# A change to a kernel

A Trainium2 kernel in raw Bass for eight cores. Each change is traced through the code before it is run; then its result is given, and at the end why.

## The inputs

From the reference program:

~~~python
kernel_name = 'mk_recurrent_d1_jaxref_4096_94b1a7'
def setup_inputs(seed: int = 0):
    np.random.seed(seed)
    _w = jnp.asarray
    def _L0_attn_setup():
        import jax, jax.numpy as jnp
        import numpy as np
        N_HEADS = 32
        N_KV_HEADS = 16
        N_EMBD = 4096
        HEAD_DIM = N_EMBD // N_HEADS
        GROUPS = N_HEADS // N_KV_HEADS
        KV_DIM = N_KV_HEADS * HEAD_DIM
        SCALE = 1.0 / np.sqrt(np.float32(N_HEADS))
        key = jax.random.key(seed)
        ks = jax.random.split(key, 4)
        B, T, C = (1, 2048, N_EMBD)
        s = 1.0 / np.sqrt(np.float32(C))
        return {'x': jax.random.normal(ks[0], (B, T, C), dtype=jnp.float32), 'Wq': jax.random.normal(ks[1], (C, C), dtype=jnp.float32) * s, 'bq': jnp.zeros((C,), dtype=jnp.float32), 'Wk': jax.random.normal(ks[2], (KV_DIM, C), dtype=jnp.float32) * s, 'bk': jnp.zeros((KV_DIM,), dtype=jnp.float32), 'Wv': jax.random.normal(ks[3], (KV_DIM, C), dtype=jnp.float32) * s, 'bv': jnp.zeros((KV_DIM,), dtype=jnp.float32)}
    _L0_attn_in = _L0_attn_setup()
    def _L0_ffn_setup():
        import jax, jax.numpy as jnp
        import numpy as np
        R = 16
        ALPHA = 32
        SCALING = ALPHA / R
        E = 8
        TOP_K = 2
        key = jax.random.key(seed)
        ks = jax.random.split(key, 5)
        B, S, D = (4, 2048, 4096)
        x = jax.random.normal(ks[0], (B, S, D), dtype=jnp.float32)
        base_W = jax.random.normal(ks[1], (D, D), dtype=jnp.float32) * 0.02
        router_W = jax.random.normal(ks[2], (E, D), dtype=jnp.float32) * 0.02
        lora_A = jax.random.normal(ks[3], (E, D, R), dtype=jnp.float32) * 0.02
        lora_B = jax.random.normal(ks[4], (E, R, D), dtype=jnp.float32) * 0.02
        return {'x': x, 'base_W': base_W, 'router_W': router_W, 'lora_A': lora_A, 'lora_B': lora_B}
    _L0_ffn_in = _L0_ffn_setup()
    _d = {
        "L0_attn_x": _L0_attn_in["x"],
        "L0_attn_Wq": _L0_attn_in["Wq"],
        "L0_attn_bq": _L0_attn_in["bq"],
        "L0_attn_Wk": _L0_attn_in["Wk"],
        "L0_attn_bk": _L0_attn_in["bk"],
        "L0_attn_Wv": _L0_attn_in["Wv"],
        "L0_attn_bv": _L0_attn_in["bv"],
        "L0_ffn_base_W": _L0_ffn_in["base_W"],
        "L0_ffn_router_W": _L0_ffn_in["router_W"],
        "L0_ffn_lora_A": _L0_ffn_in["lora_A"],
        "L0_ffn_lora_B": _L0_ffn_in["lora_B"],
    }
    _x0 = _d["L0_attn_x"]
    _d["L0_attn_x"] = jax.random.normal(jax.random.fold_in(jax.random.key(seed), 1), (4, 2048, 4096), dtype=_x0.dtype)
    del _x0
    return _d
~~~

## The kernel

This version passes the check below. Parts that the changes do not touch are left out, as marked.

~~~python
import numpy as np
import ml_dtypes
import concourse.bass as bass
import concourse.mybir as mybir
from concourse.bass_utils import run_bass_kernel_spmd
from contextlib import ExitStack
F32 = mybir.dt.float32
BF16 = mybir.dt.bfloat16
AF = mybir.ActivationFunctionType
ALU = mybir.AluOpType
AX = mybir.AxisListType
T = 2048
C = 4096
NCH = 32
NH = 8
SCALE = 1.0 / float(np.sqrt(np.float32(32)))
EPS = 1e-5
NEG = -1e30
G = 5
NHALF = NH * 48
NF = NH * 16
NSTEP = NH * 32
def step_of(s):
    return s // 32, 15 - (s % 32) // 2, s % 2
def halves_of(s):
    i, qb, _ = step_of(s)
    r = s % 32
    first = 48 * i + (2 * r if r < 16 else 16 + r)
    nk = 128 * (qb + 1)
    return [(first + h, k, min(nk, k + 1024)) for h, k in enumerate(range(0, nk, 1024))]
def step_of_half(n):
    r = n % 48
    return 32 * (n // 48) + (r // 2 if r < 32 else r - 16)
def max_no(s):
    return sum(3 if len(halves_of(r)) == 2 else 1 for r in range(s + 1))
def base_no(i, m):
    return 16 * i + 15 - m
def ts_order(i):
    return (0, 1, 2, 3) if i == 0 else (3, 2, 1, 0)
def kvq_no(tile):
    kind, i, ts = tile[0:3]
    at = ts_order(i).index(ts)
    if i == 0:
        return 4 * at + {"K": 0, "V": 1, "Q": 2}[kind] + (tile[3] if kind == "Q" else 0)
    return 16 * i + {"K": at, "V": 4 + at, "Q": 8 + 2 * at}[kind] + (tile[3] if kind == "Q" else 0)
def v_no(i, ts):
    return 4 * i + ts_order(i).index(ts)
def build_order():
    kvq = []
    for p in range(1, NH):
        tiles = [("K", p, ts) for ts in ts_order(p)] + [("V", p, ts) for ts in ts_order(p)]
        tiles += [("Q", p, ts, j) for ts in ts_order(p) for j in range(2)]
        kvq += [(t, k) for t in tiles for k in range(4)]
    base_at = {}
    for i in range(NH):
        for n in range(16):
            lead = 1 + (3 * n) // 15 if i < NH - 1 else 2
            base_at.setdefault(max(0, 32 * i + 2 * n - lead), []).append(("F", i, 15 - n))
    items, soon, late = [], [], []
    clock, vector_free, scalar_free, open_av = 0.0, 0.0, 0.0, []
    def put_ready(upto):
        nonlocal clock
        soon.sort()
        while soon and (soon[0][0] <= clock or (soon[0][1][0] == "O" and soon[0][1][1] <= upto)):
            it = soon.pop(0)[1]
            items.append(it)
            if it[0] == "O":
                clock += 0.06 * (step_of(it[1])[1] + 1)
    def put_piece(tile, k):
        nonlocal clock
        put_ready(-1)
        items.append(("P", tile, k))
        clock += 1.75
        late[:] = [(c - 1, it) for c, it in late]
        while late and late[0][0] <= 0:
            items.append(late.pop(0)[1])
        if tile[0] == "V" and k == 3:
            late.append((1, ("VT", tile[1], tile[2])))
    n = 8
    for tile, k in kvq[:n]:
        put_piece(tile, k)
    for i in range(NH):
        stop = min(64 * i + 42, len(kvq))
        weight = [1.0 + 1.2 * step_of(s)[1] / 16.0 for s in range(32 * i, 32 * i + 32)]
        base = sum(2 * len(base_at.get(s, [])) for s in range(32 * i, 32 * i + 32))
        total, placed = stop - n + base, 0
        for s in range(32 * i, 32 * i + 32):
            pieces = [(t, k) for t in base_at.get(s, []) for k in range(2)]
            target = round(total * sum(weight[:s % 32 + 1]) / sum(weight))
            i2, qb2, j2 = step_of(min(s + 2, NSTEP - 1))
            due = kvq.index((("Q", i2, qb2 // 4, j2), 3)) if i2 > 0 else 0
            while n < stop and (placed + len(pieces) < target or s % 32 == 31 or n <= due):
                pieces.append(kvq[n])
                n += 1
            placed += len(pieces)
            put_ready(s - 3)
            keys = 128 * (step_of(s)[1] + 1)
            both = len(halves_of(s)) == 2
            for h in range(len(halves_of(s))):
                items.append(("S", s, h))
            clock += keys / 2400.0
            vector_free = max(vector_free, clock) + 0.5 + keys / 960.0 + (0.3 if both else 0.0)
            scalar_free = max(scalar_free, vector_free)
            for h, (_, k0, k1) in enumerate(halves_of(s)):
                soon.append((scalar_free - 0.2, ("X", s, h)))
                scalar_free += 0.25 + (k1 - k0) / 960.0
            soon.append((scalar_free + 3.5, ("O", s)))
            for tile, k in pieces:
                put_piece(tile, k)
    clock += 1000.0
    put_ready(NSTEP)
    return items
def count_order(items):
    ends, bank, prev = {}, {}, {}
    last, holder = [-3, -2, 10 ** 6], [None, None, None]
    def begin(tile):
        b = last.index(min(last))
        bank[tile], prev[tile] = b, holder[b]
        last[b], holder[b] = 10 ** 6, tile
    def end(tile):
        ends[tile] = len(ends)
        last[bank[tile]] = ends[tile]
    for ts in range(4):
        for tile in [("K", 0, ts), ("V", 0, ts), ("Q", 0, ts, 0), ("Q", 0, ts, 1)]:
            begin(tile)
            end(tile)
    last[2] = -1
    for it in items:
        if it[0] == "P":
            if it[2] == 0:
                begin(it[1])
            if it[2] == (1 if it[1][0] == "F" else 3):
                end(it[1])
    return ends, bank, prev
def build_program():
    nc = bass.Bass("TRN2", target_bir_lowering=False)
    xb = nc.dram_tensor("xb", [4, 128, NCH, 512], F32, kind="ExternalInput")
    wkqv = nc.dram_tensor("wkqv", [33, 128, 4096], F32, kind="ExternalInput")
    wf = nc.dram_tensor("wf", [NH, 128, 8192], F32, kind="ExternalInput")
    lBi = nc.dram_tensor("lBi", [NH, 128, 256], F32, kind="ExternalInput")
    rti = nc.dram_tensor("rti", [128, 256], F32, kind="ExternalInput")
    bqi = nc.dram_tensor("bqi", [128, 16], F32, kind="ExternalInput")
    bki = nc.dram_tensor("bki", [128, 8], F32, kind="ExternalInput")
    bvi = nc.dram_tensor("bvi", [128, 8], F32, kind="ExternalInput")
    idbi = nc.dram_tensor("idbi", [128, 128], BF16, kind="ExternalInput")
    idfi = nc.dram_tensor("idfi", [8, 8], F32, kind="ExternalInput")
    maski = nc.dram_tensor("maski", [128, 128], BF16, kind="ExternalInput")
    xsel = nc.dram_tensor("xsel", [NH, T, 256], F32, kind="ExternalInput")
    out = nc.dram_tensor("out", [NH, T, 256], F32, kind="ExternalOutput")
    ORDER = build_order()
    ENDS, BANK, PREV = count_order(ORDER)
    with ExitStack() as stack:
        en = stack.enter_context
        xn = en(nc.sbuf_tensor("xn", [128, 4, NCH, 512], BF16))
        wr = [en(nc.sbuf_tensor("wr%d" % r, [128, 4096], BF16)) for r in range(2)]
        wfs = en(nc.sbuf_tensor("wfs", [128, 8192], BF16))
        kT = [en(nc.sbuf_tensor("kT%d" % r, [128, T], BF16)) for r in range(2)]
        vt = [en(nc.sbuf_tensor("vt%d" % r, [128, T], BF16)) for r in range(2)]
        qT = [en(nc.sbuf_tensor("qT%d" % j, [128, T], BF16)) for j in range(2)]
        pp = en(nc.sbuf_tensor("pp", [128, 6 * 1024], BF16))
        midgT = en(nc.sbuf_tensor("midgT", [128, T], BF16))
        gt = en(nc.sbuf_tensor("gt", [128, G * 256], F32))
        vT = en(nc.sbuf_tensor("vT", [128, 512], BF16))
        lB = en(nc.sbuf_tensor("lB", [128, 256], BF16))
        idb = en(nc.sbuf_tensor("idb", [128, 128], BF16))
        ones = en(nc.sbuf_tensor("ones", [128, 32], BF16))
        idf = en(nc.sbuf_tensor("idf", [8, 8], F32))
        maskn = en(nc.sbuf_tensor("maskn", [128, 128], BF16))
        bq = en(nc.sbuf_tensor("bq", [128, 16], F32))
        bk = en(nc.sbuf_tensor("bk", [128, 8], F32))
        bv = en(nc.sbuf_tensor("bv", [128, 8], F32))
        konst = en(nc.sbuf_tensor("konst", [128, 1], F32))
        negm = en(nc.sbuf_tensor("negm", [128, 12], F32))
        rsum = en(nc.sbuf_tensor("rsum", [128, 12], F32))
        rcp = en(nc.sbuf_tensor("rcp", [128, 4], F32))
# ... lines 176 to 182 left out
        lA = [kT[1], vt[1]]
        m32, v32, r32 = midgT.bitcast(F32)[:, 512:1024], gt[:, 0:512], gt[:, 512:1024]
        rb, mb = midgT[:, 0:512], midgT[:, 512:1024]
        lgT = pp.bitcast(F32)[0:8, 0:2048]
        lgn, l0 = gt[:, 0:128], gt[:, 128:256]
# ... lines 188 to 191 left out
        S = en(nc.psum_tensor("S", [128, 2048], F32))
        Ob = en(nc.psum_tensor("Ob", [128, 512], F32))
        pj = [en(nc.psum_tensor("pj%d" % b, [128, 512], F32)) for b in range(3)]
        Tb = pj[2]
        Tb16 = Tb.bitcast(BF16)
        sums, sqs = S[:, 1024:1536], S[:, 1536:2048]
        sem = {}
        for n in (["const_in", "cast_in", "konst_set", "sq_done", "sq_used", "p32_v", "p32_s", "mean_mm",
                   "ln_row", "ln_act", "xn_op", "lg_mm", "lg_ev", "gate_v", "gate_s", "mid_mm", "mid_done",
                   "pj_mm", "kvq_free", "s_mm", "masked", "max_done", "exp_done", "t_mm", "t_ev", "o_mm",
                   "sum_done", "rcp_done", "o_ev", "th_done", "g_done", "lb_in", "v_in", "t_in0", "t_in1", "t_in2"]
                  + ["xin%d" % n for n in range(16)]
                  + ["wr_in0", "wr_in1", "wf_in0", "wf_in1", "la_in0", "la_in1"]
                  + ["preset%d" % n for n in range(NH)]
                  + ["out_st%d" % n for n in range(G)]):
            sem[n] = en(nc.semaphore(n))
        def ring_no(tile):
            kind, i = tile[0], tile[1]
            if i == 0:
                return {"K": 0, "V": 1}[kind]
            return {"K": 4 * i - 2, "V": 4 * i - 1, "Q": 4 * i + (tile[3] if kind == "Q" else 0)}[kind]
        def av_ready(n):
            return sem["t_in%d" % (n % 3)], 16 * (n // 3 + 1)
        def block(ts):
            return slice(512 * ts, 512 * ts + 512)
        def tensor_program(E):
            def wait_bank(tile):
                old = PREV[tile]
                if old is not None and old[0] == "F":
                    E.wait_ge(sem["g_done"], base_no(old[1], old[2]) + 2)
                elif old is not None:
                    E.wait_ge(sem["kvq_free"], kvq_no(old) + 1)
            def proj_piece(tile, k):
                ts, dst = tile[2], pj[BANK[tile]]
                if tile[0] == "Q" and tile[1] == 0:
                    w, n = wfs[:, 4096 * tile[3]:4096 * (tile[3] + 1)], 0
                    insem = sem["wf_in%d" % tile[3]]
                else:
                    n = ring_no(tile) // 2
                    w, insem = wr[ring_no(tile) % 2], sem["wr_in%d" % (ring_no(tile) % 2)]
                if k == 0:
                    E.wait_ge(insem, 16 * (n + 1))
                    wait_bank(tile)
                for ch in range(8 * k, 8 * k + 8):
                    if tile == ("K", 0, ts) and ch % 4 == 0:
                        E.wait_ge(sem["xn_op"], 16 * ts + 2 * (ch // 4) + 2)
                    m = nc.tensor.matmul(dst[:, :], w[:, 128 * ch:128 * ch + 128], xn[:, ts, ch, :],
                                         start=(ch == 0), stop=(ch == NCH - 1))
                if k == 3:
                    m.then_inc(sem["pj_mm"], 1)
            def base_piece(tile, k):
                _, i, m = tile
                dst = pj[BANK[tile]][:, 0:256]
                E.wait_ge(sem["wf_in%d" % k], 16 * (i + 2))
                if k == 0:
                    wait_bank(tile)
                for ch in range(16 * k, 16 * k + 16):
                    nc.tensor.matmul(dst, xn[:, m // 4, ch, 128 * (m % 4):128 * (m % 4) + 128], wfs[:, 256 * ch:256 * ch + 256],
                                     start=(ch == 0), stop=False)
                if k == 1:
                    E.wait_ge(sem["lb_in"], 16 * (i + 1))
                    if i == 0 and m == 15:
                        E.wait_ge(sem["mid_done"], 4)
                    nc.tensor.matmul(dst, midgT[:, 128 * m:128 * m + 128], lB[:, :],
                                     start=False, stop=True).then_inc(sem["pj_mm"], 1)
            def statistics(ts, e):
                n = 8 * ts + e
                if ts > 0 and e == 0:
                    E.wait_ge(sem["ln_row"], 6 * (ts - 1) + 3)
                E.wait_ge(sem["xin%d" % (4 * ts + e // 2)], 16)
                for c in range(4):
                    nc.tensor.matmul(sums[32 * c:32 * c + 32, :], ones[:, :], xn[:, ts, 4 * e + c, :],
                                     start=(e == 0), stop=(e == 7))
                E.wait_ge(sem["sq_done"], n + 1)
                for c in range(4):
                    m = nc.tensor.matmul(sqs[32 * c:32 * c + 32, :], ones[:, :], sqb[n % 2][:, c, :],
                                         start=(e == 0), stop=(e == 7))
                m.then_inc(sem["sq_used"], 1)
            def means(ts):
                E.wait_ge(sem["p32_v"], ts + 1)
                E.wait_ge(sem["p32_s"], ts + 1)
                nc.tensor.matmul(sums, mean, p32[0], start=True, stop=True)
                nc.tensor.matmul(sqs, mean, p32[1], start=True, stop=True).then_inc(sem["mean_mm"], 1)
            def low_rank(ts):
                if ts == 2:
                    E.wait_ge(sem["ln_row"], 6 * 3 + 3)
                for ch in range(NCH):
                    if ts == 0 and ch % 16 == 0:
                        E.wait_ge(sem["la_in%d" % (ch // 16)], 16)
                    w = lA[ch // 16][:, 128 * (ch % 16):128 * (ch % 16) + 128]
                    m = nc.tensor.matmul(S[:, block(ts)], w, xn[:, ts, ch, :], start=(ch == 0), stop=(ch == NCH - 1))
                m.then_inc(sem["mid_mm"], 1)
            E.wait_ge(sem["konst_set"], 3)
# ... lines 285 to 287 left out
            for ts in range(4):
                for n, tile in enumerate([("K", 0, ts), ("V", 0, ts)]):
# ... lines 290 to 293 left out
                    if tile == ("K", 0, 3):
                        E.wait_ge(sem["cast_in"], 16)
                        for ch in range(NCH):
                            for t4 in range(4):
                                m = nc.tensor.matmul(Ob[32 * t4:32 * t4 + 8, :], rt[:, 8 * ch:8 * ch + 8], xn[:, t4, ch, :],
                                                     start=(ch == 0), stop=(ch == NCH - 1))
                        m.then_inc(sem["lg_mm"], 1)
                if ts == 3:
                    E.wait_ge(sem["lg_ev"], 4)
                    E.wait_ge(sem["const_in"], 16 * 6)
                    for tc in range(16):
                        m = nc.tensor.transpose(Tb[:, 8 * tc:8 * tc + 8], lgT[:, 128 * tc:128 * tc + 128], idf[:, :])
                    m.then_inc(sem["t_mm"], 1)
                for k in range(4):
                    proj_piece(("Q", 0, ts, 0), k)
                    if k == 0 and ts < 3:
                        means(ts + 1)
                for k in range(4):
                    proj_piece(("Q", 0, ts, 1), k)
                if ts == 3:
                    for r in range(2):
                        E.wait_ge(sem["gate_v"], 10)
                        E.wait_ge(sem["t_ev"], r + 1)
                        for b in range(8):
                            tc = 8 * r + b
                            m = nc.tensor.transpose(Tb16[:, 128 * b:128 * b + 128], wrep[:, 128 * tc:128 * tc + 128], idb[:, :])
                        m.then_inc(sem["t_mm"], 1)
                low_rank(ts)
            E.wait_ge(sem["t_ev"], 3)
            for it in ORDER:
                if it[0] == "P":
                    if it[1][0] == "F":
                        base_piece(it[1], it[2])
                    else:
                        proj_piece(it[1], it[2])
                elif it[0] == "S":
                    s, h = it[1], it[2]
                    i, qb, j = step_of(s)
                    n, k0, k1 = halves_of(s)[h]
                    if h == 0:
                        E.wait_ge(sem["kvq_free"], max(kvq_no(("K", i, t)) for t in range(qb // 4 + 1)) + 1)
                        E.wait_ge(sem["kvq_free"], kvq_no(("Q", i, qb // 4, j)) + 1)
                    if n < 2:
                        E.wait_ge(sem["mid_done"], 4)
# ... lines 338 to 345 left out
                elif it[0] == "O":
                    s = it[1]
                    i, qb, j = step_of(s)
                    E.wait_ge(sem["v_in"], 16 * max(v_no(i, t) + 1 for t in range(qb // 4 + 1)))
                    if s > 0:
                        E.wait_ge(sem["o_ev"], s)
# ... lines 352 to 358 left out
        def vector_program(E):
# ... lines 360 to 362 left out
            for ts in range(4):
# ... lines 364 to 372 left out
                E.wait_ge(sem["ln_row"], r0 + 3)
                nc.vector.tensor_scalar(v32, v32, 0.0, None, ALU.max).then_inc(sem["ln_row"], 1)
                E.wait_ge(sem["ln_act"], 2 * ts + 2)
                nc.vector.tensor_copy(rb, r32).then_inc(sem["ln_row"], 1)
                nc.vector.scalar_tensor_tensor(mb, m32, -1.0, r32, ALU.mult, ALU.mult).then_inc(sem["ln_row"], 1)
                E.wait_ge(sem["ln_row"], r0 + 6)
                for q in range(8):
# ... lines 380 to 384 left out
                    if ts == 0 and q == 0:
                        E.wait_ge(sem["const_in"], 16 * 6)
                        nc.vector.tensor_scalar(bq[:, :], bq[:, :], SCALE, None, ALU.mult).then_inc(sem["konst_set"], 1)
                        nc.vector.tensor_scalar(bv[:, :], bv[:, :], 0.5, None, ALU.mult).then_inc(sem["konst_set"], 1)
            E.wait_ge(sem["lg_mm"], 1)
            for t4 in range(4):
# ... lines 391 to 399 left out
            E.wait_ge(sem["gate_v"], 2)
            nc.vector.tensor_scalar(kp, l0, 0.0, None, ALU.is_ge).then_inc(sem["gate_v"], 1)
            E.wait_ge(sem["gate_v"], 3)
            nc.vector.scalar_tensor_tensor(kp, kp, NEG, l0, ALU.mult, ALU.add).then_inc(sem["gate_v"], 1)
# ... lines 404 to 421 left out
            for ts in range(4):
                E.wait_ge(sem["mid_mm"], ts + 1)
                nc.vector.tensor_mul(midgT[:, block(ts)], S[:, block(ts)], wbig[:, block(ts)]).then_inc(sem["mid_done"], 1)
            for it in ORDER:
                if it[0] == "S":
# ... lines 427 to 438 left out
                    nc.vector.tensor_reduce(negm[:, c + h:c + h + 1], row, AX.X, ALU.max,
                                            negate=True).then_inc(sem["max_done"], 1)
                    if both and h == 1:
                        E.wait_ge(sem["max_done"], max_no(s) - 1)
                        nc.vector.tensor_tensor(negm[:, c + 2:c + 3], negm[:, c:c + 1], negm[:, c + 1:c + 2],
                                                ALU.min).then_inc(sem["max_done"], 1)
                elif it[0] == "P" and it[1][0] == "F" and it[2] == 1:
                    _, i, m = it[1]
# ... lines 447 to 450 left out
                elif it[0] == "O":
# ... lines 452 to 455 left out
                    E.wait_ge(sem["exp_done"], halves_of(s)[-1][0] + 1)
                    if len(halves_of(s)) == 2:
                        nc.vector.tensor_add(rsum[:, c + 2:c + 3], rsum[:, c:c + 1],
                                             rsum[:, c + 1:c + 2]).then_inc(sem["sum_done"], 1)
# ... lines 460 to 468 left out
        def scalar_program(E):
            def evict(tile):
                kind, i, ts = tile[0:3]
                src = pj[BANK[tile]]
                E.wait_ge(sem["pj_mm"], ENDS[tile] + 1)
                if kind == "K":
                    if i >= 2:
                        E.wait_ge(sem["s_mm"], 48 * (i - 1))
                    nc.scalar.activation(kT[i % 2][:, block(ts)], src[:, :], AF.Identity,
                                         bias=bk[:, i:i + 1]).then_inc(sem["kvq_free"], 1)
                elif kind == "V":
                    if v_no(i, ts) > 0:
                        E.wait_ge(sem["v_in"], 16 * v_no(i, ts))
                    nc.scalar.activation(vT[:, :], src[:, :], AF.Identity, bias=bv[:, i:i + 1],
                                         scale=0.5).then_inc(sem["kvq_free"], 1)
                else:
                    j = tile[3]
                    if i >= 1:
                        reader = 32 * (i - 1) + 2 * (15 - 4 * ts) + j
                        E.wait_ge(sem["s_mm"], halves_of(reader)[-1][0] + 1)
                    n = 8 * j + i
                    nc.scalar.activation(qT[j][:, block(ts)], src[:, :], AF.Identity, bias=bq[:, n:n + 1],
                                         scale=SCALE).then_inc(sem["kvq_free"], 1)
            nc.scalar.preload_act_table_set("natural_log_exp_and_others")
            def squares(ts, e):
                n = 8 * ts + e
                E.wait_ge(sem["xin%d" % (n // 2)], 16)
                if n >= 2:
                    E.wait_ge(sem["sq_used"], n - 1)
                nc.scalar.activation(sqb[n % 2], xn[:, ts, 4 * e:4 * e + 4, :], AF.Square).then_inc(sem["sq_done"], 1)
            def partials(ts):
                E.wait_ge(sem["sq_used"], 8 * ts + 8)
                nc.scalar.activation(p32[1], sqs, AF.Identity).then_inc(sem["p32_s"], 1)
            def inverse_root(ts):
                E.wait_ge(sem["ln_row"], 6 * ts + 4)
                nc.scalar.activation(v32, v32, AF.Ln, bias=konst[:, 0:1]).then_inc(sem["ln_act"], 1)
                E.wait_ge(sem["ln_act"], 2 * ts + 1)
                nc.scalar.activation(r32, v32, AF.Exp, scale=-0.5).then_inc(sem["ln_act"], 1)
# ... lines 507 to 511 left out
            for ts in range(4):
                if ts < 3:
                    for e in range(5):
                        squares(ts + 1, e)
                else:
                    nc.scalar.preload_act_table_set("exp_and_others")
                if ts == 0:
# ... lines 519 to 524 left out
                evict(("V", 0, ts))
                if ts < 3:
                    inverse_root(ts + 1)
                else:
                    E.wait_ge(sem["gate_v"], 5)
                    nc.scalar.activation(ex, l0, AF.Exp).then_inc(sem["gate_s"], 1)
                    nc.scalar.activation(te, m2, AF.Exp).then_inc(sem["gate_s"], 1)
                evict(("Q", 0, ts, 0))
                evict(("Q", 0, ts, 1))
            E.dma_start(out[0, :, :], xsel[0, :, :]).then_inc(sem["preset0"], 16)
            for it in ORDER:
                if it[0] == "X":
                    s, h = it[1], it[2]
                    n, k0, k1 = halves_of(s)[h]
                    c = 3 * (s % 4)
                    if s % 32 == 16 and s // 32 + 1 < NH:
                        p = s // 32 + 1
                        E.dma_start(out[p, :, :], xsel[p, :, :]).then_inc(sem["preset%d" % p], 16)
                    E.wait_ge(sem["max_done"], max_no(s))
                    if n >= 3:
                        E.wait_ge(*av_ready(n - 3))
                    if s >= 4 and h == 0:
                        E.wait_ge(sem["o_ev"], s - 3)
                    top = c + 2 if len(halves_of(s)) == 2 else c
                    nc.scalar.activation(pt[n % 3][:, 0:k1 - k0], S[:, 1024 * (n % 2):1024 * (n % 2) + k1 - k0], AF.Exp,
                                         bias=negm[:, top:top + 1], scale=1.0,
                                         accum_out=rsum[:, c + h:c + h + 1]).then_inc(sem["exp_done"], 1)
                elif it[0] == "P" and it[1][0] == "F":
                    if it[2] == 1:
                        _, i, m = it[1]
                        f = base_no(i, m)
                        E.wait_ge(sem["pj_mm"], ENDS[it[1]] + 1)
                        if f >= G:
                            E.wait_ge(sem["out_st%d" % (f % G)], 16 * (f // G))
                        nc.scalar.activation(gslot[f % G], pj[BANK[it[1]]][:, 0:256], AF.Tanh,
                                             scale=0.5).then_inc(sem["th_done"], 1)
                elif it[0] == "P" and it[2] == 3:
                    evict(it[1])
        def gpsimd_program(E):
            def load_ring(n, group):
                E.dma_start(wr[n % 2][:, :], wkqv[group, :, :]).then_inc(sem["wr_in%d" % (n % 2)], 16)
            def load_base(i):
                for h in range(2):
                    E.dma_start(wfs[:, 4096 * h:4096 * h + 4096],
                                wf[i, :, 4096 * h:4096 * h + 4096]).then_inc(sem["wf_in%d" % h], 16)
                E.dma_start(lB[:, :], lBi[i, :, :]).then_inc(sem["lb_in"], 16)
            def load_x(ts):
                for q in range(4):
                    E.dma_start(xn[:, ts, 8 * q:8 * q + 8, :],
                                xb[ts, :, 8 * q:8 * q + 8, :]).then_inc(sem["xin%d" % (4 * ts + q)], 16)
            load_x(0)
            load_ring(0, 0)
            load_ring(1, 8)
            load_x(1)
            for j in range(2):
                E.dma_start(wfs[:, 4096 * j:4096 * j + 4096],
                            wkqv[16 + 8 * j, :, :]).then_inc(sem["wf_in%d" % j], 16)
            for h in range(2):
                E.dma_start(lA[h][:, :], wkqv[32, :, 2048 * h:2048 * h + 2048]).then_inc(sem["la_in%d" % h], 16)
            E.dma_start(rt, rti[:, :]).then_inc(sem["cast_in"], 16)
            load_x(2)
            load_x(3)
            E.wait_ge(sem["pj_mm"], ENDS[("K", 0, 3)] + 1)
            load_ring(2, 1)
            E.wait_ge(sem["pj_mm"], ENDS[("V", 0, 3)] + 1)
            load_ring(3, 9)
            E.wait_ge(sem["pj_mm"], ENDS[("Q", 0, 3, 1)] + 1)
            load_base(0)
            for it in ORDER:
                if it[0] == "P" and it[2] == 3:
                    tile = it[1]
                    i = tile[1]
                    nxt = {("K", i, 0): ring_no(("Q", i, 0, 0)), ("V", i, 0): ring_no(("Q", i, 0, 1)),
                           ("Q", i, 0, 0): 4 * i + 2, ("Q", i, 0, 1): 4 * i + 3}.get(tile)
                    if nxt is None or nxt > 4 * (NH - 1) + 1:
                        continue
                    group = {("K", i, 0): 16 + i, ("V", i, 0): 24 + i,
                             ("Q", i, 0, 0): i + 1, ("Q", i, 0, 1): 9 + i}[tile]
                    E.wait_ge(sem["pj_mm"], ENDS[tile] + 1)
                    load_ring(nxt, group)
                elif it[0] == "P" and it[1][0] == "F" and it[1][2] == 0 and it[2] == 1 and it[1][1] < NH - 1:
                    E.wait_ge(sem["pj_mm"], ENDS[it[1]] + 1)
                    load_base(it[1][1] + 1)
                elif it[0] == "O" and it[1] % 2 == 1:
                    s = it[1]
                    i, qb, _ = step_of(s)
                    f = base_no(i, qb)
                    if qb == 15:
                        E.wait_ge(sem["preset%d" % i], 16)
                    E.wait_ge(sem["o_ev"], s + 1)
                    E.dma_start(out[i, 128 * qb:128 * qb + 128, :], gslot[f % G],
                                accum_op=ALU.add).then_inc(sem["out_st%d" % (f % G)], 16)
            for n in range(G):
                E.wait_ge(sem["out_st%d" % n], 16 * len(range(n, NF, G)))
        def sync_program(E):
            for dst, src in [(idb, idbi), (maskn, maski), (idf, idfi), (bq, bqi), (bk, bki), (bv, bvi)]:
                E.dma_start(dst[:, :], src[:, :]).then_inc(sem["const_in"], 16)
            def transpose_v(i, ts):
                E.wait_ge(sem["kvq_free"], kvq_no(("V", i, ts)) + 1)
                if i >= 2:
                    E.wait_ge(sem["o_mm"], 32 * (i - 1))
                E.dma_start_transpose(vt[i % 2][:, block(ts)].rearrange("p (b d) -> p b d", d=128),
                                      vT[:, :]).then_inc(sem["v_in"], 16)
            for ts in range(4):
                transpose_v(0, ts)
            for it in ORDER:
                if it[0] == "VT":
                    transpose_v(it[1], it[2])
                elif it[0] == "X":
                    n, k0, k1 = halves_of(it[1])[it[2]]
                    E.wait_ge(sem["exp_done"], n + 1)
# ... lines 636 to 639 left out
        with nc.Block() as block_:
            @block_.tensor
            def _(E):
                tensor_program(E)
            @block_.vector
            def _(E):
                vector_program(E)
            @block_.scalar
            def _(E):
                scalar_program(E)
            @block_.gpsimd
            def _(E):
                gpsimd_program(E)
            @block_.sync
            def _(E):
                sync_program(E)
    return nc
def _head_cols(h):
    return [np.concatenate([np.arange(q * 128, (q + 1) * 128) for q in (8 * h + i, 16 + 8 * h + i)])
            for i in range(NH)]
def _group(w):
    n = w.shape[0]
    return w.T.reshape(NCH, 128, n).transpose(1, 0, 2).reshape(128, NCH * n)
def _host_prep(inputs):
    x = np.asarray(inputs["L0_attn_x"])
# ... lines 665 to 669 left out
    lA = np.asarray(inputs["L0_ffn_lora_A"])
    lB = np.asarray(inputs["L0_ffn_lora_B"])
    idb = np.eye(128, dtype=ml_dtypes.bfloat16)
    idf = np.eye(8, dtype=np.float32)
    mask = np.where(np.arange(128)[None, :] > np.arange(128)[:, None], np.float32(NEG),
                    np.float32(0)).astype(ml_dtypes.bfloat16)
    rt = np.ascontiguousarray(_group(rW)).astype(np.float32)
    lAg = _group(lA.transpose(0, 2, 1).reshape(128, C))
    lBf = lB.reshape(128, C)
    halves = []
    for h in range(2):
        cols = _head_cols(h)
        kv = [np.arange(1024 * h + 128 * i, 1024 * h + 128 * i + 128) for i in range(NH)]
        qr = [c[128 * j:128 * j + 128] for j in range(2) for c in cols]
        groups = [Wk[r] for r in kv] + [Wv[r] for r in kv] + [Wq[r] for r in qr]
        halves.append(dict(
            wkqv=np.stack([_group(g) for g in groups] + [lAg]).astype(np.float32),
            wf=np.stack([_group(bW[c]) for c in cols]).astype(np.float32),
            lBi=np.stack([lBf[:, c] for c in cols]).astype(np.float32),
            bqi=np.ascontiguousarray(np.stack([bq[r] for r in qr], 1)).astype(np.float32),
            bki=np.ascontiguousarray(np.stack([bk[r] for r in kv], 1)).astype(np.float32),
# ... lines 691 to 701 left out
def kernel(**inputs):
    in_maps = _host_prep(inputs)
    nc = build_program()
    res = run_bass_kernel_spmd(nc, in_maps, core_ids=list(range(8)))
    outp = np.zeros((4, T, C), dtype=np.float32)
    for c in range(8):
        b = c // 2
        o = np.asarray(res.results[c]["out"], dtype=np.float32)
        for i, cols in enumerate(_head_cols(c % 2)):
            outp[b][:, cols] = o[i]
    return outp
~~~

## The check

Each version is built for the chip and then run in the instruction-level simulator with its race detector on. The run must end, and the outputs must be finite and agree with the reference within bounds. A version can fail by a data race, a semaphore race, a deadlock, NaN or inf, wrong values, a read of memory that it has not written, or a refusal by the build. The simulator fills memory that was never written with NaN and refuses most reads of bytes that still belong to an earlier tile.

## Change 1, to the kernel above

~~~diff
--- before.py
+++ after.py
@@ -42,14 +42,16 @@
     at = ts_order(i).index(ts)
     if i == 0:
         return 4 * at + {"K": 0, "V": 1, "Q": 2}[kind] + (tile[3] if kind == "Q" else 0)
-    return 16 * i + {"K": at, "V": 4 + at, "Q": 8 + 2 * at}[kind] + (tile[3] if kind == "Q" else 0)
+    if kind == "Q":
+        return 16 * i + 8 + 4 * (at // 2) + 2 * tile[3] + at % 2
+    return 16 * i + {"K": at, "V": 4 + at}[kind]
 def v_no(i, ts):
     return 4 * i + ts_order(i).index(ts)
 def build_order():
     kvq = []
     for p in range(1, NH):
         tiles = [("K", p, ts) for ts in ts_order(p)] + [("V", p, ts) for ts in ts_order(p)]
-        tiles += [("Q", p, ts, j) for ts in ts_order(p) for j in range(2)]
+        tiles += [("Q", p, ts, j) for pair in ((3, 2), (1, 0)) for j in range(2) for ts in pair]
         kvq += [(t, k) for t in tiles for k in range(4)]
     base_at = {}
     for i in range(NH):
@@ -80,7 +82,7 @@
     for tile, k in kvq[:n]:
         put_piece(tile, k)
     for i in range(NH):
-        stop = min(64 * i + 42, len(kvq))
+        stop = min(64 * i + 46, len(kvq))
         weight = [1.0 + 1.2 * step_of(s)[1] / 16.0 for s in range(32 * i, 32 * i + 32)]
         base = sum(2 * len(base_at.get(s, [])) for s in range(32 * i, 32 * i + 32))
         total, placed = stop - n + base, 0
@@ -104,31 +106,33 @@
             for h, (_, k0, k1) in enumerate(halves_of(s)):
                 soon.append((scalar_free - 0.2, ("X", s, h)))
                 scalar_free += 0.25 + (k1 - k0) / 960.0
-            soon.append((scalar_free + 3.5, ("O", s)))
+            soon.append((scalar_free + 6.0, ("O", s)))
             for tile, k in pieces:
                 put_piece(tile, k)
     clock += 1000.0
     put_ready(NSTEP)
     return items
 def count_order(items):
-    ends, bank, prev = {}, {}, {}
+    ends, bank, prev, pieces = {}, {}, {}, 0
     last, holder = [-3, -2, 10 ** 6], [None, None, None]
     def begin(tile):
         b = last.index(min(last))
         bank[tile], prev[tile] = b, holder[b]
         last[b], holder[b] = 10 ** 6, tile
     def end(tile):
-        ends[tile] = len(ends)
+        ends[tile] = pieces - 1
         last[bank[tile]] = ends[tile]
     for ts in range(4):
         for tile in [("K", 0, ts), ("V", 0, ts), ("Q", 0, ts, 0), ("Q", 0, ts, 1)]:
             begin(tile)
+            pieces += 4
             end(tile)
     last[2] = -1
     for it in items:
         if it[0] == "P":
             if it[2] == 0:
                 begin(it[1])
+            pieces += 1
             if it[2] == (1 if it[1][0] == "F" else 3):
                 end(it[1])
     return ends, bank, prev
@@ -201,8 +205,9 @@
                    "pj_mm", "kvq_free", "s_mm", "masked", "max_done", "exp_done", "t_mm", "t_ev", "o_mm",
                    "sum_done", "rcp_done", "o_ev", "th_done", "g_done", "lb_in", "v_in", "t_in0", "t_in1", "t_in2"]
                   + ["xin%d" % n for n in range(16)]
-                  + ["wr_in0", "wr_in1", "wf_in0", "wf_in1", "la_in0", "la_in1"]
-                  + ["preset%d" % n for n in range(NH)]
+                  + ["wr%d_in%d" % (r, k) for r in range(2) for k in range(4)]
+                  + ["wf_in0", "wf_in1", "la_in0", "la_in1"]
+                  + ["preset%d" % n for n in range(8)]
                   + ["out_st%d" % n for n in range(G)]):
             sem[n] = en(nc.semaphore(n))
         def ring_no(tile):
@@ -228,32 +233,31 @@
                     insem = sem["wf_in%d" % tile[3]]
                 else:
                     n = ring_no(tile) // 2
-                    w, insem = wr[ring_no(tile) % 2], sem["wr_in%d" % (ring_no(tile) % 2)]
+                    w, insem = wr[ring_no(tile) % 2], sem["wr%d_in%d" % (ring_no(tile) % 2, k)]
+                E.wait_ge(insem, 16 * (n + 1))
                 if k == 0:
-                    E.wait_ge(insem, 16 * (n + 1))
                     wait_bank(tile)
                 for ch in range(8 * k, 8 * k + 8):
                     if tile == ("K", 0, ts) and ch % 4 == 0:
                         E.wait_ge(sem["xn_op"], 16 * ts + 2 * (ch // 4) + 2)
                     m = nc.tensor.matmul(dst[:, :], w[:, 128 * ch:128 * ch + 128], xn[:, ts, ch, :],
                                          start=(ch == 0), stop=(ch == NCH - 1))
-                if k == 3:
-                    m.then_inc(sem["pj_mm"], 1)
+                m.then_inc(sem["pj_mm"], 1)
             def base_piece(tile, k):
-                _, i, m = tile
+                _, i, tb = tile
                 dst = pj[BANK[tile]][:, 0:256]
-                E.wait_ge(sem["wf_in%d" % k], 16 * (i + 2))
+                E.wait_ge(sem["wf_in%d" % k], 16 + 64 * (i + 1))
                 if k == 0:
                     wait_bank(tile)
                 for ch in range(16 * k, 16 * k + 16):
-                    nc.tensor.matmul(dst, xn[:, m // 4, ch, 128 * (m % 4):128 * (m % 4) + 128], wfs[:, 256 * ch:256 * ch + 256],
+                    m = nc.tensor.matmul(dst, xn[:, tb // 4, ch, 128 * (tb % 4):128 * (tb % 4) + 128], wfs[:, 256 * ch:256 * ch + 256],
                                      start=(ch == 0), stop=False)
                 if k == 1:
                     E.wait_ge(sem["lb_in"], 16 * (i + 1))
-                    if i == 0 and m == 15:
+                    if i == 0 and tb == 15:
                         E.wait_ge(sem["mid_done"], 4)
-                    nc.tensor.matmul(dst, midgT[:, 128 * m:128 * m + 128], lB[:, :],
-                                     start=False, stop=True).then_inc(sem["pj_mm"], 1)
+                    m = nc.tensor.matmul(dst, midgT[:, 128 * tb:128 * tb + 128], lB[:, :], start=False, stop=True)
+                m.then_inc(sem["pj_mm"], 1)
             def statistics(ts, e):
                 n = 8 * ts + e
                 if ts > 0 and e == 0:
@@ -531,15 +535,16 @@
                     nc.scalar.activation(te, m2, AF.Exp).then_inc(sem["gate_s"], 1)
                 evict(("Q", 0, ts, 0))
                 evict(("Q", 0, ts, 1))
-            E.dma_start(out[0, :, :], xsel[0, :, :]).then_inc(sem["preset0"], 16)
+            def preset(f):
+                rows = slice(128 * (15 - f % 16), 128 * (15 - f % 16) + 128)
+                E.dma_start(out[f // 16, rows, :], xsel[f // 16, rows, :]).then_inc(sem["preset%d" % (f % 8)], 16)
+            preset(0)
+            preset(1)
             for it in ORDER:
                 if it[0] == "X":
                     s, h = it[1], it[2]
                     n, k0, k1 = halves_of(s)[h]
                     c = 3 * (s % 4)
-                    if s % 32 == 16 and s // 32 + 1 < NH:
-                        p = s // 32 + 1
-                        E.dma_start(out[p, :, :], xsel[p, :, :]).then_inc(sem["preset%d" % p], 16)
                     E.wait_ge(sem["max_done"], max_no(s))
                     if n >= 3:
                         E.wait_ge(*av_ready(n - 3))
@@ -558,23 +563,27 @@
                             E.wait_ge(sem["out_st%d" % (f % G)], 16 * (f // G))
                         nc.scalar.activation(gslot[f % G], pj[BANK[it[1]]][:, 0:256], AF.Tanh,
                                              scale=0.5).then_inc(sem["th_done"], 1)
+                        if f + 2 < NF:
+                            preset(f + 2)
                 elif it[0] == "P" and it[2] == 3:
                     evict(it[1])
         def gpsimd_program(E):
-            def load_ring(n, group):
-                E.dma_start(wr[n % 2][:, :], wkqv[group, :, :]).then_inc(sem["wr_in%d" % (n % 2)], 16)
-            def load_base(i):
-                for h in range(2):
-                    E.dma_start(wfs[:, 4096 * h:4096 * h + 4096],
-                                wf[i, :, 4096 * h:4096 * h + 4096]).then_inc(sem["wf_in%d" % h], 16)
-                E.dma_start(lB[:, :], lBi[i, :, :]).then_inc(sem["lb_in"], 16)
+            def load_ring(n, group, k):
+                E.dma_start(wr[n % 2][:, 1024 * k:1024 * k + 1024],
+                            wkqv[group, :, 1024 * k:1024 * k + 1024]).then_inc(sem["wr%d_in%d" % (n % 2, k)], 16)
+            def load_base(i, k):
+                if k == 0:
+                    E.dma_start(lB[:, :], lBi[i, :, :]).then_inc(sem["lb_in"], 16)
+                E.dma_start(wfs[:, 1024 * k:1024 * k + 1024],
+                            wf[i, :, 1024 * k:1024 * k + 1024]).then_inc(sem["wf_in%d" % (k // 4)], 16)
             def load_x(ts):
                 for q in range(4):
                     E.dma_start(xn[:, ts, 8 * q:8 * q + 8, :],
                                 xb[ts, :, 8 * q:8 * q + 8, :]).then_inc(sem["xin%d" % (4 * ts + q)], 16)
             load_x(0)
-            load_ring(0, 0)
-            load_ring(1, 8)
+            for n, group in ((0, 0), (1, 8)):
+                for k in range(4):
+                    load_ring(n, group, k)
             load_x(1)
             for j in range(2):
                 E.dma_start(wfs[:, 4096 * j:4096 * j + 4096],
@@ -585,32 +594,37 @@
             load_x(2)
             load_x(3)
             E.wait_ge(sem["pj_mm"], ENDS[("K", 0, 3)] + 1)
-            load_ring(2, 1)
+            for k in range(4):
+                load_ring(2, 1, k)
             E.wait_ge(sem["pj_mm"], ENDS[("V", 0, 3)] + 1)
-            load_ring(3, 9)
+            for k in range(4):
+                load_ring(3, 9, k)
             E.wait_ge(sem["pj_mm"], ENDS[("Q", 0, 3, 1)] + 1)
-            load_base(0)
+            for k in range(8):
+                load_base(0, k)
+            ring_next, base_next, done = [], [], 0
             for it in ORDER:
-                if it[0] == "P" and it[2] == 3:
-                    tile = it[1]
+                if it[0] == "P":
+                    done += 1
+                    tile, k = it[1], it[2]
                     i = tile[1]
-                    nxt = {("K", i, 0): ring_no(("Q", i, 0, 0)), ("V", i, 0): ring_no(("Q", i, 0, 1)),
-                           ("Q", i, 0, 0): 4 * i + 2, ("Q", i, 0, 1): 4 * i + 3}.get(tile)
-                    if nxt is None or nxt > 4 * (NH - 1) + 1:
-                        continue
-                    group = {("K", i, 0): 16 + i, ("V", i, 0): 24 + i,
-                             ("Q", i, 0, 0): i + 1, ("Q", i, 0, 1): 9 + i}[tile]
-                    E.wait_ge(sem["pj_mm"], ENDS[tile] + 1)
-                    load_ring(nxt, group)
-                elif it[0] == "P" and it[1][0] == "F" and it[1][2] == 0 and it[2] == 1 and it[1][1] < NH - 1:
-                    E.wait_ge(sem["pj_mm"], ENDS[it[1]] + 1)
-                    load_base(it[1][1] + 1)
+                    nxt = {("K", i, 0): (4 * i, 16 + i), ("V", i, 0): (4 * i + 1, 24 + i),
+                           ("Q", i, 0, 0): (4 * i + 2, i + 1), ("Q", i, 0, 1): (4 * i + 3, 9 + i)}.get(tile)
+                    if k == 3 and nxt is not None and nxt[0] <= 4 * (NH - 1) + 1:
+                        ring_next += [(nxt[0], nxt[1], q) for q in range(4)]
+                    if tile[0] == "F" and tile[2] == 0 and k == 1 and i < NH - 1:
+                        base_next += [(i + 1, q) for q in range(8)]
+                    if base_next:
+                        E.wait_ge(sem["pj_mm"], 64 + done)
+                        load_base(*base_next.pop(0))
+                    if ring_next:
+                        E.wait_ge(sem["pj_mm"], 64 + done)
+                        load_ring(*ring_next.pop(0))
                 elif it[0] == "O" and it[1] % 2 == 1:
                     s = it[1]
                     i, qb, _ = step_of(s)
                     f = base_no(i, qb)
-                    if qb == 15:
-                        E.wait_ge(sem["preset%d" % i], 16)
+                    E.wait_ge(sem["preset%d" % (f % 8)], 16 * (f // 8 + 1))
                     E.wait_ge(sem["o_ev"], s + 1)
                     E.dma_start(out[i, 128 * qb:128 * qb + 128, :], gslot[f % G],
                                 accum_op=ALU.add).then_inc(sem["out_st%d" % (f % G)], 16)
~~~

### Trace

1. The diff, hunk by hunk.
   - `kvq_no`, the `kvq` list: Q tiles of heads 1 to 7 reordered in pairs of `ts`.
   - `stop`: 42 becomes 46. "O" delay: 3.5 becomes 6.0.
   - `count_order`: `ENDS` counts pieces, not tiles.
   - Semaphores: `wr%d_in%d` per slot and quarter; eight `preset` names.
   - `proj_piece`, `base_piece`: a `pj_mm` increment per piece; a weight wait per piece; `wf_in` target `16 + 64 * (i + 1)`; `m` renamed `tb`.
   - Scalar: `preset(f)` copies 128 rows of `out`, two row blocks ahead.
   - GpSimd: `load_ring` in quarters, `load_base` in eighths, queued in `ring_next` and `base_next`, one popped per "P" item after a `pj_mm` wait. The store waits on `preset%d`.

2. Q order. For i >= 1 the list gives Q(3,0), Q(2,0), Q(3,1), Q(2,1), Q(1,0), Q(0,0), Q(1,1), Q(0,1), written (ts,j). `8 + 4 * (at // 2) + 2 * tile[3] + at % 2` gives 8, 9, 10, 11, 12, 13, 14, 15 for these. The numbers match the issue order. (Q,i,0,0) and (Q,i,0,1) stay the last users of their weights.

3. Does the first step of head 1 still find its Q? S(33) needs Q(1,3,1), whose last piece has kvq index 43. At s=31, `due` is 43 and `stop` is 46, so index 43 is placed. This closes.

4. `pj_mm`. The prologue has 16 tiles of 4 pieces, so 64. Each later piece increments once: `m.then_inc` is outside the `if k == 1` in `base_piece`. `ends[tile] = pieces - 1` and waits use `ENDS + 1`, the piece count through the tile's end. The first tile gives 3, wait 4. GpSimd's `64 + done` is the count through the current "P" item, that item included. Consistent. The bank choice uses only the ordering of `last`, and its initial values -3, -2 remain below every end.

5. Ring quarters. Each quarter of slot r has its own semaphore, with one +16 per load, and the reader waits `16 * (n + 1)` with n = `ring_no(tile) // 2`. K of head 1 has ring 2, slot 0, wait 32: loads 0 and 2 supply it. The overwrite is behind `pj_mm` of the slot's last reader, since the entries are queued at that tile's k == 3. Can a ring load be stuck behind its own reader? Ring 4i+2 is queued at (Q,i,0,0) k=3, and at least 8 pieces (Q(1,1), Q(0,1)) precede K of head i+1; 4 pops suffice. Ring 4i+1 is queued at V(i,0) k=3, and 8 pieces of Q(3,0) and Q(2,0) precede Q(3,1). Rings 4i and 4i+3 each have 16 pieces. This closes.

6. Presets. The store of block f waits `preset%d` at `16 * (f // 8 + 1)`. Block f+8 shares the name and is issued after the tanh of f+6, which waits for the out store of block f+1 (G = 5). GpSimd issued that store after its wait for preset f. So the two increments are ordered. Rows 15 - f%16 equal `qb`, as `base_no` gives.

7. Base eighths. F(i,0) k=1 pushes eight entries. The code is:
   `if base_next: E.wait_ge(sem["pj_mm"], 64 + done)` followed by `load_base(*base_next.pop(0))`.
   Let d be the "P" index of F(i,0) k=1. Eighth q is issued only after the piece at d+q completes. F(i+1,15) k=1 waits for `wf_in1` at `16 + 64 * (i + 2)`, hence for eighth 7. Is its own index at least d+8 for every i? If it is d+7, eighth 7 waits for the very piece that waits for it. So at least six other pieces must lie between F(i,0) k=1 and F(i+1,15) k=0.

8. Where the tiles lie, for i = 0. `lead` for n=15 is 1 + 45//15 = 4, so F(0,0) is at s = 30 - 4 = 26. F(1,15) has n=0, lead 1, so s = 31. F(0,1) has n=14, lead 3, s = 25. No base tile lies in steps 27 to 30. In each step `pieces` starts with the base pieces, then takes kvq pieces.

9. Totals for i = 0. n starts at 8, `stop` is 46, so 38 kvq pieces. Base pieces in steps 0 to 31: 16 tiles of head 0 and one of head 1, 34 pieces. `total` = 72. The weight sum is 32 + 0.075 * 240 = 50, so each unit of weight is 1.44 pieces.

10. Targets by running sum.
   - s=22: 39.8 gives 57.3, so 57. s=23: 41.1 gives 59.2, so 59; it has one base tile, 57 + 2 = 59.
   - s=24: 42.325 gives 60.9, so 61. s=25: 43.55 gives 62.7, so 63; one base tile, 61 + 2 = 63.
   - s=26: 44.7 gives 64.4, so 64. Base pieces alone make 63 + 2 = 65, so no kvq piece follows F(0,0) k=1 here.
   
   At the end of s=26, 65 pieces are placed, 32 of them base, so 33 kvq and n = 8 + 33 = 41.

11. What follows. s=27, target 66: one piece, n=42. s=28, 46.925 gives 67.6, target 68: two, n=44. s=29, target 69: one, n=45. s=30, target 71, but `n < stop` allows one: n=46. At s=31, n equals `stop`, and the pieces are F(1,15) k=0 and k=1 only. `due` cannot add pieces, since `n < stop` stands in front of it. Five pieces lie between, not six.

12. Running it. F(0,0) k=1 is d. Eighths 0 to 5 are issued after d to d+5. F(1,15) k=0 is d+6: it waits `wf_in0` at 16 + 128 = 144, and 16 + 64 + 64 supply it, so it runs, and eighth 6 follows. F(1,15) k=1 is d+7 and waits `wf_in1` >= 144. That semaphore has had 16 from the Q weights, 64 from head 0, and 48 from eighths 4, 5, 6: 128. Eighth 7 is behind `64 + done` with `done` counting F(1,15) k=1, whose increment is on its last matmul, after the wait. Neither side can advance.

13. Could another queue free it? `wf_in1` is incremented only by the Q loads and `load_base` in the printed GpSimd code. `pj_mm` comes from the TensorE pieces, whose issue stream is held at that wait. The omitted tensor lines do not alter the printed piece function. For i = 1, `total` is 64 + 32 = 96, scale 1.92; targets 86 at s=26 and 94 at s=30 leave 8 pieces between, so that head alone would be safe.

14. Weighing. The semaphore numbers, Q order, ring quarters and presets close. The base load does not: with `stop` = 46 only five kvq pieces stand between head 0's last base tile and head 1's first, so eighth 7 and F(1,15) k=1 wait on each other. The order is fixed in Python, so this occurs on every schedule, near the end of head 0, ahead of any output comparison. The forecast is a deadlock.

Verdict before the run: it deadlocks (chance of passing: 4 in 100).

### Result

The version deadlocked.

~~~text
DeadlockException: Deadlock detected!
simulate(): machine quiescent with 5 timeline(s) still parked — deadlock:
  Core 0: PE waits for PL, PL waits for PE.
  Core 0: PE is stuck at I-2905 (EventSemaphore, just before kernel.py:253): wf_in1 (Sem161) is 128 and must be >= 144. PL I-21358 (DMACopy, kernel.py:577) would add 16, but comes 1 instruction after I-21357, where PL is stuck; 24 more instructions would add to it.
  Core 0: PL is stuck at I-21357 (EventSemaphore, just before kernel.py:577): pj_mm (Sem117) is 143 and must be >= 144. PE I-2923 (Matmult, kernel.py:259) would add 1, but comes 18 instructions after I-2905, where PE is stuck; 624 more instructions would add to it.
  Core 0: DVE is stuck at I-15453 (EventSemaphore, just before kernel.py:453): th_done (Sem129) is 16 and must be >= 17. ACT I-19254 (Activation, kernel.py:564) would add 1, but comes 2 instructions after I-19252, where ACT is stuck; 111 more instructions would add to it.
  Core 0: ACT is stuck at I-19252 (EventSemaphore, just before kernel.py:564): pj_mm (Sem117) is 143 and must be >= 144. PE I-2923 (Matmult, kernel.py:259) would add 1, but comes 18 instructions after I-2905, where PE is stuck; 624 more instructions would add to it.
  Core 0: SP is stuck at I-22165 (EventSemaphore, just before kernel.py:652): exp_done (Sem122) is 48 and must be >= 49. ACT I-19262 (Activation, kernel.py:554) would add 1, but comes 10 instructions after I-19252, where ACT is stuck; 335 more instructions would add to it.
~~~

## Trying a fix

Step 12 holds: PE lacks eighth 7 (`wf_in1` 128 of 144), while PL waits for `pj_mm` 144, the end of that same PE piece. With the order kept, the repair must issue all eighths within six pieces of `F(0,0)`; popping two per piece does so without shortening the Q lookahead that `stop` gives.

~~~diff
--- before.py
+++ after.py
@@ -618,4 +618,5 @@
                         E.wait_ge(sem["pj_mm"], 64 + done)
                         load_base(*base_next.pop(0))
+                        load_base(*base_next.pop(0))
                     if ring_next:
                         E.wait_ge(sem["pj_mm"], 64 + done)
~~~

Eight entries leave in four pairs, the last behind piece d+3, while `F(1,15)` starts at d+6; later heads leave eight pieces between. The list length is even, so no pop meets an empty list, and the counts of `wf_in0`, `wf_in1` and `lb_in` stay. The first deadlock stopped the run at the end of head 0, so the later order with the 6.0 delay is untested; that is the main risk. Chance of passing: 84 in 100.

The patched version passed the check.

The pass confirms that two pops per "P" item cure the deadlock at head 0, and that the later heads and the 6.0 delay hide no second fault in this check; the patched version was not run on a chip. One count given before the run is wrong for one head: heads 1 to 5 leave eight pieces between, but head 6 leaves six, since `lead` is 2 for head 7 and puts F(7,15) one step earlier. The patch has room there too, because its last pair is issued behind piece d+3. No order is added: each eighth still follows the last old reader. Given up is the spacing of one eighth per piece; each of four pieces now releases two.

## Why change 1 failed

The deciding rule is in the code: a load must not wait for the piece that reads it. An eighth of the base weights has to wait for no piece after the last reader of the old weights, F(i,0) k=1; every later piece in its wait is pacing. The first kernel waited for that reader alone and then issued both halves at once. A chip would hang too: the Trainium skill's page on debugging hangs names unsatisfiable semaphore waits as a cause.

The trace in hindsight. The forecast was right. Steps 7 to 12 decided it, and their counts hold when recounted: with the 8 leading pieces, F(0,0) k=1 is number 73 and F(1,15) k=1 number 80. Step 13 set the omitted tensor lines aside; the message confirms the values of step 12. The first run stopped too early to test steps 2 to 6 beyond head 0; the patched version ran to the end with those parts unchanged. Step 13's safe head 1 (eight pieces between, recounted) ran only with two pops per piece, so its safety with one pop rests on the count.

To carry over. When a bulk weight load is split into parts released one per completed piece, count the pieces between the last old reader and the first new one in the generated order. The part a piece reads must be issued without waiting for that piece or for a later one.
